# A change to a kernel

A Trainium2 kernel in raw Bass. Each change is traced through the code before it is run; then its result is given, and at the end why.

## The inputs

From the reference program:

~~~python
kernel_name = 'mk_prb_d1_jaxref_r8_59ca1d'
~~~

The reference program's inputs, by name, type and shape:

~~~text
L0_attn_x: float32 [4, 1024, 128]
L0_attn_Wq: float32 [128, 128]
L0_attn_bq: float32 [128]
L0_attn_Wk: float32 [128, 32]
L0_attn_bk: float32 [32]
L0_attn_Wv: float32 [128, 32]
L0_attn_bv: float32 [32]
L0_attn_Wo: float32 [128, 128]
L0_attn_bo: float32 [128]
L0_attn_g1: float32 [128]
L0_attn_b1: float32 [128]
L0_attn_Wf1: float32 [128, 512]
L0_attn_bf1: float32 [512]
L0_attn_Wf2: float32 [512, 128]
L0_attn_bf2: float32 [128]
L0_attn_g2: float32 [128]
L0_attn_b2: float32 [128]
L0_ffn_wqkv: float32 [2, 128, 1536]
L0_ffn_q_scale: float32 [2, 64]
L0_ffn_k_scale: float32 [2, 64]
L0_ffn_wo: float32 [2, 512, 128]
L0_ffn_ln_g: float32 [2, 128]
L0_ffn_ln_b: float32 [2, 128]
L0_ffn_w1: float32 [2, 128, 682]
L0_ffn_b1: float32 [2, 682]
L0_ffn_w2: float32 [2, 341, 128]
L0_ffn_b2: float32 [2, 128]
~~~

## The kernel

This version passes the check below. Parts that the changes do not touch are left out, as marked.

~~~python
from contextlib import ExitStack
import concourse.bass as bass
from concourse import mybir
F32 = mybir.dt.float32
F32R = mybir.dt.float32r
BF16 = mybir.dt.bfloat16
I32 = mybir.dt.int32
ALU = mybir.AluOpType
ACT = mybir.ActivationFunctionType
AX_X = mybir.AxisListType.X
P = 128
BATCH, T, D = 4, 1024, 128
TILES = T // P
CH = 512
CHUNKS = T // CH
TPC = CH // P
LAYERS = 2
A_KV, A_GRP, A_HD, A_WIN, A_FF = 4, 4, 8, 32, 4
B_H, B_HD, B_WIN = 8, 64, 64
B_QK = 2 * B_H * B_HD // P
# ... lines 21 to 24 left out
A_W = T // A_WIN // A_QUARTERS
# ... lines 26 to 31 left out
V_L = 19
(VL_G, VL_B, VL_B2, VL_QS, VL_B1) = (0, 1, 2, 3, 5)
VL_N = 11
V_N = V_L + LAYERS * VL_N
# ... lines 36 to 41 left out
USE0 = {}
_n = 0
for _name, _k in STAGES:
    USE0[_name] = _n
    _n += _k
RING = 4
def qk_use(l, c, k):
    return USE0[f"qk{l}{c}"] + (k if c == 0 or k < 4 else 4 + 2 * (k - 4))
def qk_tile(k):
    return (k + 4) % B_QK
# ... lines 52 to 57 left out
def program(nc, x, wa, wo, wf1, wf2, wvr, vec, wb, wob, w1, w2, tabs, ident, center, ones, sum_heads, cbf, out):
    ctx = ExitStack()
    with ctx:
        def sb(name, shape, dt=F32):
            return ctx.enter_context(nc.sbuf_tensor(name, shape, dt))
        def sem(name):
            return ctx.enter_context(nc.semaphore(name))
# ... lines 65 to 68 left out
        vec_s = sb("vec_s", [P, V_N])
# ... lines 70 to 74 left out
        tab_s = sb("tab_s", [P, 6, T])
        ident_s = sb("ident_s", [P, P])
        center_s = sb("center_s", [P, P])
        ones_s = sb("ones_s", [P, P])
        sum_s = sb("sum_s", [P, 2, 32])
        eps_s = sb("eps_s", [P, 1])
        inv_norm = sb("inv_norm", [P, CHUNKS, TPC, 4, 4])
# ... lines 82 to 97 left out
        with (nc.sbuf_tensor("qZ", [P, T // A_WIN, A_GRP, A_WIN], F32) as qZ, nc.sbuf_tensor("kD", [P, T], F32) as kD,
              nc.sbuf_tensor("O_sb", [P, 2, A_W, A_KV, A_HD], F32) as O_sb,
              nc.sbuf_tensor("OT", [P, TILES, P], F32) as OT, nc.sbuf_tensor("H_sb", [P, 2, CH], F32) as H_sb):
            pass
        qk = sb("qk", [P, B_QK, T])
        vB = sb("vB", [P, TILES, B_H * B_HD])
        vS = sb("vS", [P, TILES, B_H * B_HD])
        vbd = vS[:, 4:8, :].rearrange("p a (w g e) -> p (a w) g e", g=A_KV, e=2 * A_E)
        x_tok = vS[:, 2:4, :].rearrange("p a (t d) -> p (a t) d", d=D)
        hA = sb("hA", [P, T])
        oT = sb("oT", [P, 4, T])
        with nc.sbuf_tensor("a_prob", [P, 4, CH], F32) as a_prob, nc.sbuf_tensor("a_probT", [P, 4, CH], F32) as a_probT:
            pass
        with nc.sbuf_tensor("prob", [P, 2, 2, 4, P], F32) as prob, nc.sbuf_tensor("probT", [P, 2, 2, 4, P], F32) as probT:
            pass
        raw = sb("raw", [P, 4, CH])
        rot = sb("rot", [P, 4, CH])
        sq = sb("sq", [P, 4, CH])
        pc = sb("pc", [P, 2, CH])
        ps_ = sb("ps_", [P, 2, CH])
        pm = vS[:, TILES - 2:TILES, :]
        ss = vS[:, TILES - 2:TILES, :]
        rT = sb("rT", [24, 2, CH], BF16)
        a_rec = sb("a_rec", [P, A_KV, A_W])
        gel = pm
        stat = sb("stat", [P, TILES, 6])
        mv = sb("mv", [P, TILES, 2])
        nw = sb("nw", [P, 4, 64])
        rsp = sb("rsp", [P, 2, TPC, 24], BF16)
# ... lines 127 to 130 left out
        bank = ctx.enter_context(nc.psum_tensor("bank", [P, 8, 512], F32))
# ... lines 132 to 134 left out
        tab_b_in = sem("rotation_tables_b_loaded")
# ... lines 136 to 138 left out
        setup_v = sem("setup_vector")
        setup_p = sem("setup_pool")
        setup_mm = sem("setup_products")
        setup_link = sem("setup_step")
# ... lines 143 to 149 stand in the diff
        win_rec = sem("window_sums_inverted")
        win_norm = [sem("window_probs_scaled_vector"), sem("window_probs_scaled_pool")]
        win_turned = sem("window_probs_turned")
        win_laid = [sem("turned_probs_copied_vector"), sem("turned_probs_copied_scalar")]
        win_heads = sem("window_heads_ready")
        tok_norm = sem("tokens_normed")
# ... lines 156 to 161 stand in the diff
        sums_copied = sem("sums_of_squares_copied")
        sums_turned = sem("sums_of_squares_turned")
        rot_rdy = [sem(f"rows_exchanged{s}") for s in range(4)]
        rsp_rdy = sem("norms_split")
# ... lines 166 to 194 left out
        def cc(c):
            return slice(c * CH, (c + 1) * CH)
# ... lines 197 to 207 left out
        def linker(dve, semaphore):
            steps = [0]
            def link(ins):
                steps[0] += 1
                ins.then_inc(semaphore, 1)
                dve.wait_ge(semaphore, steps[0])
            return link
# ... lines 215 to 221 stand in the diff
            for _ in range(3):
                link(dve.tensor_tensor(t, y, y, ALU.mult))
                link(dve.scalar_tensor_tensor(s, t, -0.5, v, ALU.mult, ALU.mult))
                link(dve.scalar_tensor_tensor(y, s, 1.5, y, ALU.add, ALU.mult))
        def token_moments(dve, link):
            for t in range(TILES):
                ins = dve.bn_stats(stat[:, t, :], xn_tok[:, t, :])
            link(ins)
            for t in range(TILES):
# ... lines 231 to 243 left out
        with nc.Block() as block:
            @block.sync
            def _(sp):
                sp.dma_start(xn_tok[:, :, :], tokens(x, 0)).then_inc(first_x, 16)
# ... lines 248 to 267 left out
            def _(pe):
# ... lines 269 to 274 left out
                for j in range(A_GRP):
                    mm = pe.matmul(bank[:, 1, 0:1], wo_s[:, j, :], bias[:, V_BVR:V_BVR + 1],
# ... lines 277 to 279 left out
            def _(dve):
                dve.wait_ge(first_x, 16)
                link = linker(dve, setup_link)
# ... lines 283 to 302 left out
        def pair(br, c, k):
            return c * 2 + k if br < 0 else 4 + br * 16 + c * 8 + k
        def taken(eng, i):
            eng.wait_ge(drained[i % RING], i // RING + 1)
        def use_wait(eng, i):
            if i >= RING:
                eng.wait_ge(drained[i % RING], i // RING)
# ... lines 310 to 314 left out
        RAW0 = {0: 2, 1: 2 + 16 + 2}
        def on(l, t):
            return l * TILES + t
# ... lines 318 to 323 left out
        with nc.Fori(0, BATCH) as b:
            with nc.Block() as block:
                out_b = tokens(out, b)
                @block.sync
                def _(sp):
                    sp.wait_ge(tok_norm, TILES)
                    sp.wait_ge(mm_full, 4)
                    sp.dma_start(xn_tok[:, :, :], tokens(x, b + 1)).then_inc(next_in, 16)
                    for jb in range(LAYERS * CHUNKS * B_QK):
                        l, slot = jb // (CHUNKS * B_QK), jb % 4
                        sp.wait_ge(raw_rdy, RAW0[l] + jb % (CHUNKS * B_QK) + 1)
                        if jb >= 4:
# ... lines 336 to 351 stand in the diff
                        sp.wait_ge(out_rdy, c + 1)
                        sp.dma_start(out_b[:, c * TPC:(c + 1) * TPC, :],
                                     x_tok[:, c * TPC:(c + 1) * TPC, :]).then_inc(out_done, 16)
# ... lines 355 to 360 stand in the diff
                        pool.memset(vbd[64 * half:64 * half + 64, :, :, A_E * half + A_HD:A_E * half + A_HD + 1],
                                    1.0).then_inc(a_ones, 1)
                        pool.wait_ge(a_ones, half + 1)
                    for br in (-1, 0, 1):
                        for c in range(CHUNKS):
                            for k in range(2 if br < 0 else B_QK):
                                j = pair(br, c, k)
                                if br < 0:
# ... lines 369 to 382 stand in the diff
                            pool.wait_ge(win_rec, n + 1)
                            p = prob[:, t % 2, 1, :, :]
                            pool.tensor_tensor(p, p, wide(recb[:, t % 2, 1, :]), ALU.mult).then_inc(win_norm[1], 1)
                @block.tensor
                def _(pe):
                    def product(i, parts, signal=True):
                        use_wait(pe, i)
                        m = parts[0][0].shape[1]
                        n = parts[0][1].shape[1]
                        for q, (lhs, rhs) in enumerate(parts):
                            mm = pe.matmul(bank[0:m, i % RING, 0:n], lhs, rhs, start=(q == 0),
                                           stop=(q == len(parts) - 1))
                        mm.then_inc(mm_full, 1)
                    def group_scores(n, pieces):
                        if n == 0:
                            pe.wait_ge(sum_rdy, pair(-1, CHUNKS - 1, 0) + 1)
# ... lines 399 to 406 left out
                        for m in range(n, n + pieces):
                            pe.matmul(bank[:, m % 4, :], identb, amask[m < A_KV], start=True, stop=False,
                                      skip_group_check=True)
                        for w in range(A_W):
                            for m in range(n, n + pieces):
# ... lines 412 to 416 left out
                                mm = pe.matmul(bank[:, m % 4, n0:(w + 1) * 2 * A_WIN], qZ[r, q0 // A_WIN, :, :].rearrange("p j q -> p (j q)"),
                                               kD[r, k0:q0 + A_WIN], start=False, stop=(w == A_W - 1),
                                               skip_group_check=True)
                        mm.then_inc(a_scored, 1)
                    def group_turn(n):
# ... lines 422 to 424 left out
                        for m in range(4):
                            mm = pe.transpose(turn_bank[n % 2][:, m * P:(m + 1) * P], a_prob[:, n % 4, m * P:(m + 1) * P],
                                              ident_s[:, :])
                        mm.then_inc(a_turned, 1)
                    def group_weigh(n):
# ... lines 430 to 436 left out
                        for m in range(4):
                            mm = pe.matmul(head_bank[quarter % 2][32 * m:32 * m + 32, g * P:(g + 1) * P],
# ... lines 439 to 441 left out
                    def group_tokens(quarter):
                        pe.wait_ge(a_rows, quarter + 1)
                        for g in range(A_KV):
                            mm = pe.transpose(head_bank[quarter % 2][:, g * P:(g + 1) * P],
                                              H_sb[:, quarter % 2, g * P:(g + 1) * P], ident_s[:, :])
                        mm.then_inc(a_token, 1)
                    def group_back(quarter):
                        pe.wait_ge(a_even, quarter + 1)
                        for t in range(2):
                            mm = pe.transpose(head_bank[quarter % 2][:, t * P:(t + 1) * P],
# ... lines 452 to 467 left out
                    def group_out():
# ... lines 469 to 471 left out
                        for j in range(A_GRP):
                            for w in range(4):
                                r = slice(32 * w, 32 * w + 32)
                                mm = pe.matmul(bank[:, (u + w) % RING, 0:TILES * A_WIN], wo_s[r, j, :],
                                               OT[r, :, j * A_WIN:(j + 1) * A_WIN], start=(j == 0),
                                               stop=(j == A_GRP - 1), skip_group_check=True)
                                if j == A_GRP - 1:
                                    mm.then_inc(mm_full, 1)
                    def window_scores(l, t):
                        if t >= 2:
                            pe.wait_ge(win_exp, 2 * on(l, t - 1))
# ... lines 483 to 488 stand in the diff
                                      skip_group_check=True)
                        for h in range(4):
                            for half in range(2):
                                q0 = t * P + 64 * half
                                w = min(q0, B_WIN) + 64
                                for g in range(2):
                                    r = slice(64 * g, 64 * g + 64)
                                    mm = pe.matmul(dst[64 * half:64 * half + 64, g, (h + 1) * P - w:(h + 1) * P],
                                                   qk[r, h, q0:q0 + 64], qk[r, 4 + h, q0 + 64 - w:q0 + 64],
                                                   start=False, stop=(h == 3), skip_group_check=True)
                        mm.then_inc(win_scored, 1)
                    def window_turn(l, t):
                        for g in range(2):
                            pe.wait_ge(win_norm[g], on(l, t) + 1)
                            if on(l, t):
                                pe.wait_ge(win_laid[g], on(l, t))
                            for h in range(4):
                                mm = pe.transpose(turn_bank[g][:, h * P:(h + 1) * P], prob[:, t % 2, g, h, :],
                                                  ident_s[:, :])
                            mm.then_inc(win_turned, 1)
                    def window_weigh(l, t):
# ... lines 510 to 516 stand in the diff
                            for half in range(2):
                                for g in range(2):
                                    v = (vB if half else vS)[:, t, (2 * h + g) * B_HD:(2 * h + g + 1) * B_HD]
                                    mm = pe.matmul(head_bank[t % 2][64 * g:64 * g + 64,
                                                                    h * P + 64 * half:h * P + 64 * half + 64],
                                                   v, probT[:, t % 2, g, h, 64 * half:64 * half + 64],
                                                   start=True, stop=True, skip_group_check=True)
                        mm.then_inc(win_heads, 1)
                    def window_attention(l):
                        window_scores(l, 0)
                        for t in range(TILES):
                            if t + 1 < TILES:
                                window_scores(l, t + 1)
                            if t >= 2:
                                window_weigh(l, t - 2)
                            if t >= 1:
                                window_turn(l, t - 1)
                        window_weigh(l, TILES - 2)
                        window_turn(l, TILES - 1)
                        window_weigh(l, TILES - 1)
# ... lines 537 to 555 left out
                    for c in range(CHUNKS):
                        for w in range(2):
                            i = USE0["in"] + 2 * c + w
                            use_wait(pe, i)
                            if w:
                                pe.wait_ge(tok_norm, (c + 1) * TPC)
                            for tt in range(TPC):
                                t = c * TPC + tt
                                tok = (xn_tok if w == 0 else h_tok)[:, t, :]
                                mm = pe.transpose(bank[:, i % RING, tt * P:(tt + 1) * P], tok, ident_s[:, :])
                            mm.then_inc(mm_full, 1)
# ... lines 567 to 572 left out
                    for wp in range(T // (2 * A_WIN)):
                        for half in range(2):
                            at = (2 * wp + half) * A_WIN
                            mm = pe.matmul(head_bank[0][64 * half:64 * half + 64, wp * 32:(wp + 1) * 32],
                                           hTz[:, at:at + 2 * A_WIN], wa_s[:, WA_V:WA_V + 32], start=True, stop=True,
                                           skip_group_check=True)
                    mm.then_inc(a_val, 1)
                    attention()
                    group_out()
                    layernorm("a_ln", lambda c: aT[:, cc(c)],
                              lambda c: [taken(pe, USE0["a_wo"] + w) for w in range(4)])
                    pe.wait_ge(late_in, 16 * 4)
                    for l in range(LAYERS):
# ... lines 586 to 600 stand in the diff
                            for tt in range(TPC):
                                mm = pe.transpose(bank[0:24, 6 + c, tt * 64:(tt + 1) * 64].bitcast(BF16),
                                                  rsp[:, c, tt, :], identb)
                            mm.then_inc(rt_full, 1)
                        def spread_norms(c, tiles):
                            pe.wait_ge(rt_rdy, l * CHUNKS + c + 1)
                            for k in tiles:
                                product(norm_use(l, c, k), [(seln[:, k * P:(k + 1) * P], rT[:, c, :])])
                        for c in range(CHUNKS):
                            pe.wait_ge(shift_rdy, l * 4 + c + 1)
                            for k in range(B_QK):
                                u, at = qk_use(l, c, k), qk_tile(k) * P
                                product(u, [(wb_s[:, l, at:at + P], hT[:, cc(c)])])
                                if k == 5:
                                    sum_squares(c, 0)
                                if c and k == 3:
                                    turn_norms(0)
                                if c and k >= 4:
                                    spread_norms(0, (k - 4,))
                            if l == 0 and c == 0:
                                ln_mean("a_ln")
# ... lines 622 to 631 stand in the diff
                        for c in range(CHUNKS):
                            pe.wait_ge(on_rdy, on(l, (c + 1) * TPC))
                            product(USE0[f"wo{l}"] + c, [(wob_s[:, l, f, :], oT[:, f, cc(c)]) for f in range(4)])
                        a_hidden(l, 0)
                        layernorm(f"ln{l}", lambda c: hT[:, cc(c)],
# ... lines 637 to 640 left out
                        def mlp_hidden(c, tiles):
                            pe.wait_ge(hn_rdy, (l + 1) * CHUNKS + c + 1)
# ... lines 643 to 657 left out
                    for c in range(CHUNKS):
# ... lines 659 to 661 left out
                        for tt in range(TPC):
                            t = c * TPC + tt
                            mm = pe.transpose(bank[:, i % RING, tt * P:(tt + 1) * P], aT[:, t * P:(t + 1) * P],
# ... lines 665 to 667 left out
                def _(act):
                    def attention():
# ... lines 670 to 673 left out
                        def lay(n):
# ... lines 675 to 677 left out
                            act.activation(a_probT[:, n % 4, :], turn_bank[n % 2], ACT.Copy).then_inc(a_laid, 1)
                        def rows(quarter):
                            act.wait_ge(a_heads, A_KV * (quarter + 1))
                            act.activation(H_sb[:, quarter % 2, :], head_bank[quarter % 2], ACT.Copy).then_inc(a_rows, 1)
                        def keep(quarter):
                            act.wait_ge(a_back, quarter + 1)
                            act.activation(OT[:, 2 * quarter:2 * quarter + 2, :],
                                           head_bank[quarter % 2][:, 0:2 * P].rearrange("p (t q) -> p t q", t=2),
                                           ACT.Copy).then_inc(a_kept, 1)
# ... lines 687 to 695 left out
                    def window_probs(l, t):
                        act.wait_ge(win_max, on(l, t) + 1)
                        if on(l, t) >= 2:
                            act.wait_ge(win_turned, 2 * (on(l, t) - 1))
                        for g in range(2):
                            for h in range(4):
                                ins = act.activation(prob[:, t % 2, g, h, :], s_bank[t % 2][:, g, h * P:(h + 1) * P],
                                                     ACT.Exp, bias=negb[:, t % 2, g, h:h + 1],
                                                     scale=query_norm(t)[:, h, g:g + 1],
                                                     accum_out=sumb[:, t % 2, g, h:h + 1])
                            ins.then_inc(win_exp, 1)
                    def window_lay(l, t):
                        act.wait_ge(win_turned, 2 * on(l, t) + 2)
                        if on(l, t) >= 2:
                            act.wait_ge(win_heads, on(l, t) - 1)
                        act.activation(probT[:, t % 2, 1, :, :], turn_bank[1].rearrange("p (h q) -> p h q", h=4),
                                       ACT.Copy).then_inc(win_laid[1], 1)
                    def window_out(l, t):
                        act.wait_ge(win_heads, on(l, t) + 1)
                        act.activation(oT[:, :, t * P:(t + 1) * P],
                                       head_bank[t % 2].rearrange("p (f q) -> p f q", f=4), ACT.Copy).then_inc(on_rdy, 1)
                    def window_attention(l):
                        for t in range(TILES):
                            window_probs(l, t)
                            if t >= 2:
                                window_out(l, t - 2)
                            if t >= 1:
                                window_lay(l, t - 1)
                        window_out(l, TILES - 2)
                        window_lay(l, TILES - 1)
                        window_out(l, TILES - 1)
# ... lines 727 to 730 left out
                    def layernorm(name):
                        for c in range(CHUNKS):
                            i = USE0[name] + c
                            centred, square, _, _ = ln_buffers(name, c)
                            act.wait_ge(mm_full, i + 1)
                            act.activation(centred, bank[:, i % RING, :], ACT.Copy).then_inc(raw_rdy, 1)
                            act.activation(square, bank[:, i % RING, :], ACT.Square).then_inc(drained[i % RING], 1)
                    def ln_root(name):
# ... lines 739 to 743 left out
                        for c in range(CHUNKS):
                            taken(act, u + c)
                            _, _, log, root = ln_buffers(name, c)
                            act.activation(root, log, ACT.Exp, scale=-0.5).then_inc(rstd_rdy, 1)
                    def a_hidden(c, half):
                        for q in range(2):
                            i, f = USE0[f"a_hid{c}{half}"] + q, 2 * half + q
                            act.wait_ge(mm_full, i + 1)
                            act.activation(oT[:, f, cc(c)], bank[:, i % RING, :], ACT.Gelu,
                                           bias=bias[:, V_BF1 + f:V_BF1 + f + 1]).then_inc(drained[i % RING], 1)
                    for c in range(CHUNKS):
                        for w in range(2):
                            i = USE0["in"] + 2 * c + w
                            act.wait_ge(mm_full, i + 1)
                            act.activation(xc(c) if w == 0 else hT[:, cc(c)], bank[:, i % RING, :], ACT.Copy)\
                               .then_inc(drained[i % RING], 1)
                    def apart(c):
                        act.wait_ge(sum_rdy, pair(-1, c, 1) + 1)
# ... lines 762 to 768 left out
                    for half in range(2):
                        r = slice(64 * half, 64 * half + 64)
                        act.activation(vbd[r, :, :, A_E * half:A_E * half + A_HD],
                                       head_bank[0][r, :].rearrange("p (w g d) -> p w g d", g=A_KV, d=A_HD),
                                       ACT.Copy).then_inc(a_vlaid, 1)
                    apart(1)
# ... lines 775 to 780 stand in the diff
                               .then_inc(rt_rdy, 1)
                        for c in range(CHUNKS):
                            for k in range(B_QK):
                                i, j = qk_use(l, c, k), pair(l, c, k)
# ... lines 785 to 808 stand in the diff
                                act.activation(vB[:, t, :], bank[:, i % RING, :], ACT.Copy)\
                                   .then_inc(drained[i % RING], 1)
                        copy_norms(1)
                        window_attention(l)
# ... lines 813 to 816 left out
                        for c in range(CHUNKS):
                            for f, (s, w) in enumerate(HID_T):
                                i = ffn_use(l, c, 2 * f + 1)
                                n = (l * CHUNKS + c) * 3 + f
                                act.wait_ge(mm_full, i + 1)
# ... lines 822 to 825 left out
                                act.activation(gel[0:w, n % 2, :], bank[0:w, i % RING, :], ACT.Gelu,
                                               bias=bias[0:w, bc:bc + 1]).then_inc(drained[i % RING], 1)
                @block.vector
                def _(dve):
                    link = linker(dve, v_link)
                    def rotate(br, c, k, i, ct, st):
                        j = pair(br, c, k)
                        A = br < 0
                        if j >= 2:
                            dve.wait_ge(sum_rdy, j - 1)
                        if A:
                            bq, bqr = (V_BQ, V_BQR) if k else (V_BK, V_BKR)
                            dve.wait_ge(mm_full, i + 1)
                            dve.scalar_tensor_tensor(pc[:, j % 2, :], bank[:, i % RING, :], bias[:, bq:bq + 1], ct,
                                                     ALU.add, ALU.mult).then_inc(drained[i % RING], 1)
                            dve.wait_ge(mm_full, i + 2)
                            dve.scalar_tensor_tensor(ps_[:, j % 2, :], bank[:, (i + 1) % RING, :],
# ... lines 843 to 853 stand in the diff
                            if n % pieces == 0:
                                dve.wait_ge(a_scored, n // pieces + 1)
                            s_ = bank[:, n % 4, :].rearrange("p (w k) -> p w k", w=A_W)
                            link(dve.tensor_reduce(a_max[:, n % 4, :], s_, AX_X, ALU.max))
# ... lines 858 to 862 left out
                        def even(quarter):
# ... lines 864 to 868 left out
                            dve.tensor_tensor(O_sb[:, quarter % 2, :, :, :].rearrange("p w g d -> p g w d"),
                                              o[:, :, :, 0:A_HD],
                                              a_rec[:, :, :].unsqueeze(3).to_broadcast([P, A_KV, A_W, A_HD]),
                                              ALU.mult).then_inc(a_even, 1)
# ... lines 873 to 880 left out
                    def window_maxima(l, t):
                        dve.wait_ge(win_scored, on(l, t) + 1)
                        if on(l, t) >= 2:
                            dve.wait_ge(win_exp, 2 * (on(l, t) - 1))
                        b_ = negb[:, t % 2, :, :]
                        link(dve.tensor_reduce(b_, s_bank[t % 2].rearrange("p g (h k) -> p g h k", h=4),
                                               AX_X, ALU.max, negate=True))
                        dve.tensor_tensor(b_, b_, query_norm(t).rearrange("p h g -> p g h"), ALU.mult).then_inc(win_max, 1)
                    def window_lay(l, t):
                        dve.wait_ge(win_turned, 2 * on(l, t) + 1)
                        if on(l, t) >= 2:
                            dve.wait_ge(win_heads, on(l, t) - 1)
                        dve.tensor_copy(probT[:, t % 2, 0, :, :], turn_bank[0].rearrange("p (h q) -> p h q", h=4))\
                           .then_inc(win_laid[0], 1)
                    def window_scale(l, t):
                        n = on(l, t)
                        dve.wait_ge(win_exp, 2 * n + 1)
                        link(dve.reciprocal(recb[:, t % 2, 0, :], sumb[:, t % 2, 0, :]))
                        p = prob[:, t % 2, 0, :, :]
                        dve.tensor_tensor(p, p, wide(recb[:, t % 2, 0, :]), ALU.mult).then_inc(win_norm[0], 1)
                        dve.wait_ge(win_exp, 2 * n + 2)
# ... lines 902 to 910 stand in the diff
                                window_lay(l, t - 1)
                            window_scale(l, t)
                        window_lay(l, TILES - 1)
                    def layernorm(name):
                        for c in range(CHUNKS):
                            dve.wait_ge(raw_rdy, RAWLN[name] + c + 1)
                            dve.wait_ge(rstd_rdy, ln_n(name, c) + 1)
                            if name == "a_ln":
                                dst, centred, root = hA[:, cc(c)], oT[:, 0, cc(c)], oT[:, 3, cc(c)]
                            else:
                                dst, centred, root = hT[:, cc(c)], raw[:, c, :], ps_[:, c, :]
                            dve.tensor_tensor(dst, centred, root, ALU.mult).then_inc(hn_rdy, 1)
                    def shift(c):
                        dve.tensor_copy(hT[0:64, cc(c)], xT[0:64, 1 + c * CH:1 + (c + 1) * CH])
                        dve.tensor_copy(hT[64:128, cc(c)], xT[64:128, c * CH:(c + 1) * CH]).then_inc(shift_rdy, 1)
                    for t in range(TILES):
                        dve.tensor_scalar(h_tok[:, t, :], xn_tok[:, t, :], xn_stat[:, t, 0:1], xn_stat[:, t, 1:2],
                                          ALU.subtract, ALU.mult).then_inc(tok_norm, 1)
                    u = USE0["a_proj"]
                    def apart(c):
                        dve.wait_ge(sum_rdy, pair(-1, c, 1) + 1)
# ... lines 932 to 942 left out
                    for c in range(CHUNKS):
                        shift(c)
                    for w in range(4):
                        i = USE0["a_wo"] + w
                        dve.wait_ge(mm_full, i + 1)
                        dst, src = (z.rearrange("p (t w q) -> p t w q", w=4, q=A_WIN)[:, :, w, :]
                                    for z in (aT[:, :], xT[:, 1:1 + T]))
                        dve.scalar_tensor_tensor(dst, bank[:, i % RING, 0:TILES * A_WIN].rearrange("p (t q) -> p t q", t=TILES),
                                                 bias[:, V_BO:V_BO + 1], src, ALU.add, ALU.add)\
                           .then_inc(drained[i % RING], 1)
# ... lines 953 to 963 stand in the diff
                            link(dve.tensor_copy(part[0], y))
                            link(dve.tensor_tensor(r_, y, part[0], ALU.subtract))
                            link(dve.tensor_copy(part[1], r_))
                            dve.tensor_tensor(part[2], r_, part[1], ALU.subtract).then_inc(rsp_rdy, 1)
                        def scale(c, tiles):
                            for k in tiles:
                                i = norm_use(l, c, k)
                                dve.wait_ge(sum_rdy, pair(l, c, k) + 1)
                                dve.wait_ge(mm_full, i + 1)
                                z = qk[:, qk_tile(k), cc(c)]
                                dve.tensor_tensor(z, bank[:, i % RING, :], z, ALU.mult)\
                                   .then_inc(drained[i % RING], 1)
                        for c in range(CHUNKS):
                            for k in range(B_QK):
                                if c and k == 0:
                                    norms(0)
                                if c and k >= 4:
                                    scale(0, (k - 4,))
                                r = 2 if k < 4 else 0
                                rotate(l, c, k, qk_use(l, c, k), tab_s[:, r, cc(c)], tab_s[:, r + 1, cc(c)])
# ... lines 984 to 993 stand in the diff
                            dve.tensor_tensor(xc(c), bank[:, i % RING, :], xc(c), ALU.add)\
                               .then_inc(drained[i % RING], 1)
                            taken(dve, i)
                            shift(c)
                        if l == 0:
                            dve.wait_ge(next_in, 16)
                            norm_tokens(dve, link)
                        else:
                            keep_moments(dve, link)
                        i = USE0[f"a_out{l}"]
                        dve.wait_ge(mm_full, i + 1)
                        dve.scalar_tensor_tensor(aT[:, cc(l)], bank[:, i % RING, :], vec_s[:, V_BF2:V_BF2 + 1],
                                                 aT[:, cc(l)], ALU.add, ALU.add).then_inc(drained[i % RING], 1)
                        layernorm(f"ln{l}")
                        def gated(c, tiles):
                            for f in tiles:
# ... lines 1010 to 1012 left out
                                dve.wait_ge(mm_full, i + 1)
                                taken(dve, i + 1)
                                bc = vl + VL_B1 + f
                                dve.scalar_tensor_tensor(oT[0:w, f, cc(c)], bank[0:w, i % RING, :],
                                                         bias[0:w, bc:bc + 1], gel[0:w, n % 2, :], ALU.add,
                                                         ALU.mult).then_inc(drained[i % RING], 1)
                        def mlp_sum(c):
                            i = ffn_use(l, c, 6)
                            dve.wait_ge(mm_full, i + 1)
# ... lines 1022 to 1035 left out
                    for c in range(CHUNKS):
                        i = USE0["out"] + c
                        dve.wait_ge(mm_full, i + 1)
                        tt = slice(c * TPC, (c + 1) * TPC)
# ... lines 1040 to 1074 left out
    for part in range(2):
# ... lines 1076 to 1159 left out
~~~

## The check

Each version is built for the chip and then run in the instruction-level simulator with its race detector on. The run must end, and the outputs must be finite and agree with the reference within bounds. A version can fail by a data race, a semaphore race, a deadlock, NaN or inf, wrong values, a read of memory that it has not written, or a refusal by the build. The simulator fills memory that was never written with NaN and refuses most reads of bytes that still belong to an earlier tile. The race detector takes semaphore waits and drains, with what follows from them, as order. Queue order serves between TensorE's matmuls and transposes, except in the row-tile case below; on another engine it does not order a compute instruction's write after an earlier compute instruction's read, whatever the distance. It also counts as data races, when nothing orders them, two engines on one PSUM bank and 32-partition quadrant, reads included; two matmuls from different row tiles of one tiling mode into one bank and quadrant; and two Pool instructions in which different Q7 cores both read or both write the same 16 partitions, the cores being counted from each operand's start partition. A wait on an engine's compute instruction covers its earlier compute instructions. Most reads of SBUF or PSUM bytes last written under another tensor's name are refused, padding included.

## Change 1, to the kernel above

~~~diff
--- before.py
+++ after.py
@@ -143,7 +143,7 @@
         first = s_load.num
         x_in = sem("x_loaded")
         next_in = sem("next_x_loaded")
-        v_shifted = sem("values_shifted")
+        v_shifted = [sem(f"values_shifted{t}") for t in range(TILES)]
         win_scored = sem("window_scores_ready")
         win_max = sem("window_maxima_ready")
         win_exp = sem("window_probs_ready")
@@ -156,6 +156,7 @@
         mm_full = sem("product_ready")
         drained = [sem(f"bank{b}_drained") for b in range(RING)]
         raw_rdy = sem("raw_copied")
+        squared = sem("squares_ready")
         prod_rdy = sem("rotary_products")
         sum_rdy = sem("rotated")
         ss_done = sem("squares_summed")
@@ -215,7 +216,7 @@
         def inv_root(dve, link, src, c, op, n, root=None):
             v, y, t, s = (nw[:, r, 0:n] for r in range(4))
             if root is not None:
-                v, t, s = (z.rearrange("p (a e) -> p a e", e=4) for z in (v, t, s))
+                v, t, s = (z.rearrange("p (a e) -> p a e", e=root.shape[-1]) for z in (v, t, s))
                 y = root
             link(dve.tensor_scalar(v, src, c, None, op))
             link(dve.tensor_scalar(y.bitcast(I32), v.bitcast(I32), -0.5, float(0x5F3759DF), ALU.mult, ALU.add))
@@ -336,16 +337,17 @@
                             sp.wait_ge(prod_rdy, jb - 3)
                         for r in range(2):
                             sp.dma_start(rot[r::2, slot, :], raw[1 - r::2, slot, :]).then_inc(rot_rdy[slot], 16)
-                        if jb % B_QK == B_QK - 1:
-                            c = jb // B_QK % CHUNKS
-                            for t in range(c * TPC, (c + 1) * TPC):
+                        if jb // B_QK % CHUNKS:
+                            k = jb % B_QK
+                            for t in range(TPC, TILES) if k == B_QK - 1 else (k,) if k < TPC else ():
                                 taken(sp, values_use(l, t))
-                            if l:
-                                sp.wait_ge(win_heads, on(l, 0))
-                            t0, t1 = c * TPC, (c + 1) * TPC
-                            sp.dma_start(vS[64:128, t0:t1, :], vB[0:64, t0:t1, :]).then_inc(v_shifted, 16)
-                            u1 = min(t1, TILES - 1)
-                            sp.dma_start(vS[0:64, t0 + 1:u1 + 1, :], vB[64:128, t0:u1, :]).then_inc(v_shifted, 16)
+                                if t == TPC:
+                                    sp.wait_ge(sums_turned, 3 * l + 3)
+                                if l:
+                                    sp.wait_ge(win_heads, on(l, 0))
+                                sp.dma_start(vS[64:128, t, :], vB[0:64, t, :]).then_inc(v_shifted[t], 16)
+                                if t + 1 < TILES:
+                                    sp.dma_start(vS[0:64, t + 1, :], vB[64:128, t, :]).then_inc(v_shifted[t + 1], 16)
                     sp.wait_ge(win_heads, LAYERS * TILES)
                     sp.dma_start(x_tok[:, :, :], tokens(x, b)).then_inc(x_in, 16)
                     for c in range(CHUNKS):
@@ -355,6 +357,13 @@
                     sp.wait_ge(out_done, 16 * CHUNKS)
                 @block.gpsimd
                 def _(pool):
+                    def exchanged(l, c, k):
+                        j = pair(l, c, k)
+                        jb = j - 4
+                        pool.wait_ge(rot_rdy[jb % 4], 32 * (jb // 4 + 1))
+                        pool.wait_ge(sum_rdy, j - 1)
+                        pool.tensor_tensor(ps_[:, j % 2, :], rot[:, jb % 4, :],
+                                           tab_s[:, 3 if k < 4 else 1, cc(c)], ALU.mult).then_inc(prod_rdy, 1)
                     pool.memset(vbd[:, :, :, :], 0.0).then_inc(a_zero, 1)
                     pool.wait_ge(a_zero, 1)
                     for half in range(2):
@@ -369,14 +378,21 @@
                                     taken(pool, USE0["a_proj"] + c * 4 + 2 * k)
                                     taken(pool, USE0["a_proj"] + c * 4 + 2 * k + 1)
                                     dst = sq[:, c, :] if k else kD[:, cc(c)]
-                                else:
-                                    pool.wait_ge(prod_rdy, j - 4 + 1)
-                                    dst = qk[:, qk_tile(k), cc(c)]
-                                if br == 0 and c == 0 and k == 0:
-                                    pool.wait_ge(mm_full, USE0["a_wo"] + 4)
-                                elif br > 0 and c == 0 and k == 0:
-                                    pool.wait_ge(win_scored, on(br, 0))
-                                pool.tensor_tensor(dst, pc[:, j % 2, :], ps_[:, j % 2, :],
+                                    pool.tensor_tensor(dst, pc[:, j % 2, :], ps_[:, j % 2, :],
+                                                       ALU.add).then_inc(sum_rdy, 1)
+                                    continue
+                                if c == 0 and k == 0:
+                                    if br:
+                                        pool.wait_ge(win_scored, on(br, 0))
+                                    else:
+                                        pool.wait_ge(mm_full, USE0["a_wo"] + 4)
+                                        pool.wait_ge(tab_b_in, 16)
+                                    exchanged(br, 0, 0)
+                                if k + 1 < B_QK or c + 1 < CHUNKS:
+                                    exchanged(br, c + (k + 1) // B_QK, (k + 1) % B_QK)
+                                pool.wait_ge(prod_rdy, j - 4 + 1)
+                                taken(pool, qk_use(br, c, k))
+                                pool.tensor_tensor(qk[:, qk_tile(k), cc(c)], pc[:, j % 2, :], ps_[:, j % 2, :],
                                                    ALU.add).then_inc(sum_rdy, 1)
                         for t in range(TILES if br >= 0 else 0):
                             n = on(br, t)
@@ -483,6 +499,8 @@
                         elif t == 0:
                             for i in range(USE0[f"wo{l}"] - RING, USE0[f"wo{l}"]):
                                 taken(pe, i)
+                        if t % TPC == 0:
+                            pe.wait_ge(sum_rdy, pair(l, t // TPC, B_QK - 1) + 1)
                         dst = s_bank[t % 2]
                         for g in range(2):
                             pe.matmul(dst[:, g, :], identb, wmask[t == 0], start=True, stop=False,
@@ -510,7 +528,7 @@
                         for g in range(2):
                             pe.wait_ge(win_laid[g], on(l, t) + 1)
                         taken(pe, values_use(l, t))
-                        pe.wait_ge(v_shifted, 32 * (l * CHUNKS + t // TPC + 1))
+                        pe.wait_ge(v_shifted[t], (32 if t else 16) * (l + 1))
                         if on(l, t) >= 2:
                             pe.wait_ge(on_rdy, on(l, t) - 1)
                         for h in range(4):
@@ -586,15 +604,19 @@
                         def sum_squares(c, part):
                             for m in range(4):
                                 k = 4 * part + m
-                                taken(pe, qk_use(l, c, k))
-                                mm = pe.matmul(bank[32 * m:32 * m + 32, 4 + c, :], sum_s[:, part, :], sq[:, m, :],
-                                               start=(part == 0), stop=(part == 1), skip_group_check=True)
+                                pe.wait_ge(squared, pair(l, c, k) - 3)
+                                alone = c == 1
+                                mm = pe.matmul(bank[32 * m:32 * m + 32, 4 + (c and not part), :], sum_s[:, part, :],
+                                               sq[:, m, :], start=(alone or part == 0), stop=(alone or part == 1),
+                                               skip_group_check=True)
                             mm.then_inc(ss_done, 1)
-                        def turn_sums(c):
-                            pe.wait_ge(sums_copied, l * CHUNKS + c + 1)
+                        def turn_sums(n):
+                            pe.wait_ge(sums_copied, l * 3 + n + 1)
+                            if n == 2:
+                                pe.wait_ge(rsp_rdy, l * CHUNKS + 1)
                             for tt in range(TPC):
-                                mm = pe.transpose(bank[:, 4 + c, tt * P:(tt + 1) * P],
-                                                  ss[:, c, tt * P:(tt + 1) * P], ident_s[:, :])
+                                mm = pe.transpose(bank[:, 4 + n % 2, tt * P:(tt + 1) * P],
+                                                  ss[:, n % 2, tt * P:(tt + 1) * P], ident_s[:, :])
                             mm.then_inc(sums_turned, 1)
                         def turn_norms(c):
                             pe.wait_ge(rsp_rdy, l * CHUNKS + c + 1)
@@ -622,10 +644,15 @@
                             for tt in range(TPC):
                                 t = c * TPC + tt
                                 product(USE0[f"v{l}{c}"] + tt, [(hT[:, t * P:(t + 1) * P], wb_s[:, l, 1024:1536])])
-                                if tt == 0:
+                                if c == 0 and tt == 0:
                                     sum_squares(c, 1)
-                                if tt == 1:
-                                    turn_sums(c)
+                                if c == 0 and tt == 1:
+                                    turn_sums(0)
+                                if c and tt == 0:
+                                    turn_sums(1)
+                                if c and tt == 1:
+                                    sum_squares(c, 1)
+                        turn_sums(2)
                         turn_norms(1)
                         spread_norms(1, range(4))
                         window_attention(l)
@@ -775,6 +802,9 @@
                     attention()
                     layernorm("a_ln")
                     for l in range(LAYERS):
+                        def copy_sums(n):
+                            act.wait_ge(ss_done, l * 4 + n + 2)
+                            act.activation(ss[:, n % 2, :], bank[:, 4 + n % 2, :], ACT.Copy).then_inc(sums_copied, 1)
                         def copy_norms(c):
                             act.wait_ge(rt_full, l * CHUNKS + c + 1)
                             act.activation(rT[:, c, :], bank[0:24, 6 + c, 0:256].bitcast(BF16), ACT.Copy)\
@@ -785,24 +815,25 @@
                                 jb = j - 4
                                 act.wait_ge(mm_full, i + 1)
                                 if jb >= 4:
-                                    act.wait_ge(prod_rdy, jb - 3)
+                                    act.wait_ge(rot_rdy[jb % 4], 32 * (jb // 4))
                                 g = V_L + l * VL_N + VL_QS + qk_tile(k) // 4
                                 act.activation(raw[:, jb % 4, :], bank[:, i % RING, :], ACT.Identity,
                                                scale=vec_s[:, g:g + 1]).then_inc(raw_rdy, 1)
                                 if jb >= 4:
                                     act.wait_ge(ss_done, jb // 4)
-                                act.activation(sq[:, jb % 4, :], bank[:, i % RING, :], ACT.Square)\
-                                   .then_inc(drained[i % RING], 1)
+                                act.activation(sq[:, jb % 4, :], bank[:, i % RING, :], ACT.Square).then_inc(squared, 1)
                                 if c and k == 3:
                                     copy_norms(0)
                             if l == 0 and c == 0:
                                 ln_root("a_ln")
+                            if c:
+                                copy_sums(1)
                             for tt in range(TPC):
                                 i, t = USE0[f"v{l}{c}"] + tt, c * TPC + tt
-                                if tt == 0:
-                                    act.wait_ge(ss_done, (l * CHUNKS + c + 1) * 2)
-                                    act.activation(ss[:, c, :], bank[:, 4 + c, :], ACT.Copy)\
-                                       .then_inc(sums_copied, 1)
+                                if c == 0 and tt == 0:
+                                    copy_sums(0)
+                                if c and tt == 2:
+                                    copy_sums(2)
                                 act.wait_ge(mm_full, i + 1)
                                 if l:
                                     act.wait_ge(win_heads, on(l, 0))
@@ -843,11 +874,10 @@
                                                      bias[:, bqr:bqr + 1], st, ALU.add, ALU.mult)\
                                .then_inc(drained[(i + 1) % RING], 1)
                         else:
-                            jb = j - 4
-                            dve.wait_ge(raw_rdy, RAW0[br] + c * 8 + k + 1)
-                            dve.tensor_tensor(pc[:, j % 2, :], raw[:, jb % 4, :], ct, ALU.mult)
-                            dve.wait_ge(rot_rdy[jb % 4], 32 * (jb // 4 + 1))
-                            dve.tensor_tensor(ps_[:, j % 2, :], rot[:, jb % 4, :], st, ALU.mult).then_inc(prod_rdy, 1)
+                            qs = V_L + br * VL_N + VL_QS + qk_tile(k) // 4
+                            dve.wait_ge(squared, j - 3)
+                            dve.scalar_tensor_tensor(pc[:, j % 2, :], bank[:, i % RING, :], vec_s[:, qs:qs + 1], ct,
+                                                     ALU.mult, ALU.mult).then_inc(drained[i % RING], 1)
                     RAWLN = {"a_ln": 0, "ln0": 2 + 16, "ln1": 2 + 16 + 2 + 16}
                     def attention():
                         def maximum(n, pieces):
@@ -902,9 +932,11 @@
                         if n >= 2:
                             dve.wait_ge(win_norm[1], n - 1)
                         dve.reciprocal(recb[:, t % 2, 1, :], sumb[:, t % 2, 1, :]).then_inc(win_rec, 1)
-                    def window_attention(l):
+                    def window_attention(l, norms):
                         window_maxima(l, 0)
                         for t in range(TILES):
+                            if t == 1:
+                                norms(2)
                             if t + 1 < TILES:
                                 window_maxima(l, t + 1)
                             if t >= 1:
@@ -953,11 +985,14 @@
                     dve.wait_ge(tab_b_in, 16)
                     for l in range(LAYERS):
                         vl = V_L + l * VL_N
-                        def norms(c):
-                            dve.wait_ge(sums_turned, l * CHUNKS + c + 1)
-                            y = inv_norm[:, c, :, :, :].rearrange("p t k e -> p (t k) e")
-                            inv_root(dve, link, bank[:, 4 + c, :].rearrange("p (t e) -> p t e", e=32)[:, :, 0:4], 1e-24,
-                                     ALU.max, 64, y)
+                        def norms(n):
+                            dve.wait_ge(sums_turned, l * 3 + n + 1)
+                            c, e0, e1 = ((0, 0, 4), (1, 0, 2), (1, 2, 4))[n]
+                            y = inv_norm[:, c, :, :, e0:e1].rearrange("p t k e -> p (t k) e")
+                            inv_root(dve, link, bank[:, 4 + n % 2, :].rearrange("p (t e) -> p t e", e=32)[:, :, e0:e1],
+                                     1e-24, ALU.max, 16 * (e1 - e0), y)
+                            if n == 2:
+                                return
                             y = inv_norm[:, c, :, :, 0:2]
                             r_ = nw[:, 2, 0:32].rearrange("p (t k e) -> p t k e", t=TPC, k=4)
                             part = [rsp[:, c, :, 8 * m:8 * (m + 1)].rearrange("p t (k e) -> p t k e", k=4) for m in range(3)]
@@ -984,10 +1019,8 @@
                             if l == 0 and c == 0:
                                 layernorm("a_ln")
                         norms(1)
-                        for k in range(4, B_QK):
-                            dve.wait_ge(sum_rdy, pair(l, 1, k) + 1)
                         scale(1, range(4))
-                        window_attention(l)
+                        window_attention(l, norms)
                         for c in range(CHUNKS):
                             i = USE0[f"wo{l}"] + c
                             dve.wait_ge(mm_full, i + 1)
~~~

### Trace

1. Hunks in order.
- `v_shifted` becomes one semaphore per tile, and `squared` is new.
- `inv_root` takes its `e` from `root`.
- SP shifts values tile by tile during c=1.
- Pool gains `exchanged` (rot × table into `ps_`, `prod_rdy`), run one step ahead of the add, and the add gains `taken`.
- `window_scores` waits on `sum_rdy` at t=0 and t=4, and `window_weigh` waits on `v_shifted[t]`.
- `sum_squares` for c=1 splits over banks 5 (part 0) and 4 (part 1). `turn_sums` and `copy_sums` take n=0,1,2.
- ScalarE squares now signal `squared`, and raw reuse waits on `rot_rdy`.
- VectorE `rotate` reads PSUM with a scale and drains the bank.
- `norms(2)` moves into window attention at t==1, and VectorE's waits for query sums go.

2. `squared` counts. `pair(0,0,0)`=4 gives `j - 3`=1, the first square. j=11 gives 8 and j=35 gives 32, the last of 2×16. ScalarE's raw copy and square both read the bank before the signal; VectorE reads it only after `squared` and then increments `drained`. PE's `use_wait` follows `drained`. No two engines meet on a ring bank.

3. Raw and rot slots. At jb=4 ScalarE waits `rot_rdy[0]`≥32, both DMAs of jb=0; at jb=15, `rot_rdy[3]`≥96, the DMAs of jb=11. VectorE no longer reads raw in `rotate`. SP overwrites rot slot jb%4 after `prod_rdy`≥jb-3, which is Pool's product of jb-4. The two DMAs on one semaphore are waited for by their full total, and the next pair starts only after Pool has consumed this one.

4. `ps_` and `pc`. `exchanged` for j waits `sum_rdy`≥j-1, so add j-2, the previous reader of slot j%2, is complete. j=4 waits 3, covering A's j=2. For l=1, j=20 writes `ps_[0]`, which `ln0` used as root; `rot_rdy` there follows raw, the product and hT, hence VectorE's earlier reads. `pc` has the `sum_rdy` wait in `rotate`. The add waits `taken(pool, qk_use(...))` for pc and `prod_rdy`≥j-3 for `ps_`.

5. Does Pool's look-ahead deadlock? Add j waits for raw j+1. At c=0, k=7 it needs raw of c=1, k=0. That needs the four value products, whose ring slots need rotates k=4..7; of Pool's adds rotate 7 needs only those through add 5, which needs exchange 6. It proceeds. At c=1, k=4, ScalarE's square waits `ss_done`≥3, issued by PE after product k=5 (use 6). That needs use 2 drained, by rotate 2, needing add 0. Norm use 5 needs use 1 and `rt_rdy`; the latter follows `copy_norms(0)` at k=3, `turn_norms(0)` and `norms(0)`, which needs only `sums_turned`≥1. Use 7 needs rotate 3, which VectorE issues before `scale(0, (0,))`. No cycle.

6. `ss_done` is 4 per layer: c0p0, c0p1, c1p0, c1p1. `copy_sums(n)` waits 2, 3, 4 and reads banks 4, 5, 4, which match the writers. `sum_squares(1,1)` overwrites bank 4 with the first turned sums: `norms(0)` read them before its `rsp_rdy`, and PE waited on that in `turn_norms(0)` at c=1, k=3. `ss` slot 0 is rewritten after `ss_done`=4, later on PE than `turn_sums(0)`. `turn_sums(1)` waits `sums_copied`≥2 and `turn_sums(2)` waits ≥3, in order with ScalarE's copies. Each lone part has start and stop, so it holds no stale sum.

7. Shapes. `norms(1)` uses e 0:2 and n=32; `rearrange(..., e=2)` gives [P,16,2]. The source slice of bank 5 is [P,16,2], and y merges t (stride 16) with k (stride 4). `norms(2)` takes 2:4 from bank 4. k<4 (part 0) gives keys, spread from e 0:2, and part 1 gives queries. `sum_s` columns are not printed; the old spread of 0:2 to keys supports this split. The new `scalar_tensor_tensor` has one PSUM tensor input and an SBUF pointer scalar, which is legal.

8. Shifts. Tile 0 gets one DMA (16 per layer), tiles 1..7 two. Tile 4's early half is issued at k=3, while `ss` is vS tiles 6 and 7. SP waits `sums_turned`≥3l+3 before t=4, so tile 6, first touched by t=5's second DMA, is free. vbd tile 4 at l=0 is overwritten only after values drained behind attention on PE. For l=1, `win_heads`≥8 covers layer 0's value reads on PE. PE's `wait_ge(v_shifted[t], ...)` takes each tile's full total.

9. Removed `sum_rdy` waits on VectorE. Scores for t=0 wait pair(l,0,7)+1 and `taken` for the last four ring uses, the scaled keys of c=1. t=4 waits pair(l,1,7)+1, covering chunk-1 queries. Pool finishes these adds before its window work, from rotates already issued. VectorE's `scale(1, ...)` still waits for its own keys.

10. `norms(2)` reads bank 4 at VectorE t==1, after `window_scale(l, 0)`. PE's `window_turn(l, 0)` can run once `win_norm` is met, so is bank 4 `turn_bank[0]`? The lines defining `turn_bank` and `head_bank` are left out. Scores of A use banks 0..3, so the two pairs share 4..7. If the turn banks were 4 and 5, the transpose would meet this read unordered, a PSUM race. If the head banks are 4 and 5, the first writer is `window_weigh(l, 0)`, which waits `win_laid[0]`≥on(l,0)+1, signalled by `window_lay(l, 0)`, behind the linked `norms(2)`. The printed lines do not settle this. Placement just ahead of that lay fits the second layout.

11. Does `norms(2)` disturb users of `inv_norm`? It writes chunk 1's e 2:4. ScalarE at t<4 reads chunk 0, and its t=4 use waits `win_max`, issued after. Layer 0's reads precede layer 1's writes through `win_exp`. `nw` is VectorE's alone, and every link waits.

12. Forecast. Counts, slots and cycles close. The riskiest access is the late read of bank 4 in `norms(2)`, closed by `pe.wait_ge(win_laid[g], on(l, t) + 1)` if the head banks hold bank 4. The remaining risk is a PSUM race under the other hidden layout. A pass is expected.

Verdict before the run: it passes the check (chance of passing: 72 in 100).

### Result

The version failed with a data race.

~~~text
RaceCondition: Single-core race (core 0)
WRITE(prob) without proper synchronization with prior op READ(raw) that updates rows_exchanged3 to 112, but this WRITE only waited on rows_exchanged3 >= 96. The prior op is SDMA packets on HWDGE queue of SP (qSPDynamicHW) engines 0,1,2,3,4,5,6,7,8,9,10,11,12,13,14,15 (#49 on engine 0).
Prior Instruction I-346 :  SP DMACopy wait:S[rotary_products]>=12 out=[dt.float32@rot_set+1536:[[4096, 64], [1, 512]]] in=[dt.float32@raw_set+3584:[[4096, 64], [1, 512]]] queue=qSPDynamicHW mode=Copy oob_is_err=True cce_op=AluOpType.bypass single_packet=False ant_dge_precooked=False  update:S[rows_exchanged3]+=16
Current Instruction I-2718 : ACT Activation out=[dt.float32@prob_set+1536:[[2048, 128], [1, 128]], dt.float32@sumb_set+12:[[16, 128], [1, 1]]] in=[dt.float32@bank_set+1536:[[4096, 128], [1, 128]], dt.float32@negb_set+12:[[16, 128], [1, 1]], dt.float32@inv_norm_set+19:[[128, 128], [1, 1]], 0] func=ActivationFunctionType.Exp 
~~~

## Trying a fix

The reader is the first of the two DMAs of jb=15, l=0: `rot_rdy[3]` goes from 96 to 112, and its `rotary_products`>=12 is `jb - 3`. It reads `raw` slot 3. The writer is `window_probs(0, 1)`, g=1, h=0, at `prob` element 1536. `prob` likely shares `raw`'s bytes, as both are laid out from the same point. Formerly `rotate` waited `rot_rdy` on VectorE, so `win_max` carried it. The change moved that wait to Pool's `exchanged`. The last `rotate`, j=19, waits `sum_rdy`>=18: adds through j=17 and the look-ahead exchange of j=18, so jb=14. Only jb=15 stays open; layer 1 has the same gap at jb=31. ScalarE's 96 is its own reuse wait at jb=15. The writer needs both last DMAs: `rot_rdy[3]`>=128*(l+1) at t=1. Waiting there keeps early scores free of the last add. `probT` in slot 3 already follows Pool through `win_norm[1]`.

~~~diff
--- before.py
+++ after.py
@@ -723,4 +723,6 @@
                     def window_probs(l, t):
                         act.wait_ge(win_max, on(l, t) + 1)
+                        if t == 1:
+                            act.wait_ge(rot_rdy[3], 128 * (l + 1))
                         if on(l, t) >= 2:
                             act.wait_ge(win_turned, 2 * (on(l, t) - 1))
~~~

Slot 3 takes four pairs per layer at 32 each, so 128 and 256 are its full totals, and later pairs need ScalarE's later copies. The DMAs need only raw copies and Pool products issued before, so no cycle arises. Slots 0 to 2 are already ordered through `sum_rdy`>=18. The main risk is a second fault that this one hid, above all the late read of bank 4 in `norms(2)`, whose bank layout is left out. Chance of passing: 77 in 100.

The patched version failed with a data race.

~~~text
PsumBankConflict: PSUM bank conflict (core 0): PE WRITE(bank) and the earlier DVE READ(bank) both use PSUM bank 4, partitions 0-31, and nothing orders them: the earlier instruction is DVE instruction #222 and engine PE is only synchronized with DVE instructions through #220. Two engines may not access one 2048-byte PSUM bank within the same 32-partition quadrant at the same time, reads included and whether or not their bytes overlap (here partitions 0-127 on DVE and 0-127 on PE): the bank is one single-ported RAM per partition and the hardware does not arbitrate. On trn2 the NEFF runs to completion and NRT reports TRAINIUM_NC_ERROR_TYPE_PSUM_COLLISION (NRT_EXEC_COMPLETED_WITH_ERR, code 1004), a colliding read can return corrupted data and a colliding Activation or DVE write is mostly dropped; measured for every pairing of a PE write, an Activation read or write and a DVE read or write in one block, clean across quadrants and across banks. Order the two with a semaphore wait, or put them on different banks. (neuron-cc's scheduler fences such pairs, in a pass concourse does not run; Ti
~~~

### A second try, on top of the first

The first fault is gone: the new message names PSUM bank 4, not `rows_exchanged3`. Another fault that it hid now shows, the case step 10 left open. The order is: `window_scale(l, 0)` on VectorE ends with the multiply that signals `win_norm[0]` and the reciprocal that signals `win_rec`; `norms(2)` then reads bank 4. PE's `window_turn(l, 0)` waits `win_norm[0]` before its g=0 transposes into `turn_bank[0]`. That fits the message: #220 the multiply, #221 the reciprocal, #222 the late read. `turn_bank[0]` is then likely bank 4. The change's `if t == 1:` places the read too late. With the bank and PE's waits left as they are, the read must precede the multiply behind `win_norm[0]`. Running `norms(2)` at t=0 supplies that through the existing wait, after `window_maxima(l, 0)`, in both layers. Bank 5's reader, `norms(1)`, is already earlier.

~~~diff
--- before.py
+++ after.py
@@ -938,5 +938,5 @@
                         window_maxima(l, 0)
                         for t in range(TILES):
-                            if t == 1:
+                            if t == 0:
                                 norms(2)
                             if t + 1 < TILES:
~~~

`win_norm[0]` of tile 0 is now signalled after every linked step of `norms(2)`, so PE's g=0 transposes follow the bank 4 read. PE issues `turn_sums(2)` before the first scores, and it depends on nothing in window attention, so no cycle arises. `nw` stays in VectorE order, and `inv_norm` gets only chunk 1 entries, earlier than before. What remains is a third hidden race or a left-out line. Chance of passing: 85 in 100.

The patched version passed the check.

The pass confirms that both places are ordered in the simulator; it was not run on a chip. The first hunk ran alone and the first message did not return; the second hunk was not run without the first. The patch cures both faults. Bank 4 for `turn_bank[0]` stays inferred. Tile 0's scaling and tile 1's maxima now wait for `norms(2)`; a call just before `window_scale(l, 0)` would spare those maxima. "The DMAs need only raw copies" is false: SP issues jb=15's after its earlier `taken(sp, values_use(l, t))` waits.

## Why change 1 failed

A compute instruction's write must be ordered after an earlier DMA's read of the same bytes, and here the full completion count is the evidence. Before the change VectorE's own `dve.wait_ge(rot_rdy[jb % 4], 32 * (jb // 4 + 1))` supplied it for `window_probs`, and the loop of `sum_rdy` waits ahead of `window_attention(l)` covered it again.

A chip has the hazard too: the Trainium skill's DMA page makes the full completion count the evidence of landed data, and in the failing version ScalarE's write follows no wait for it: Pool's `exchanged` waits for it, but nothing carries that wait to the write. A late exchange would read probabilities; visible damage depends on timing (not run).

The second rule is that of PSUM: two engines on one bank and quadrant need an order, reads included, and a signal does not cover what its engine issues after it. Before the change every read of the sums preceded window attention.

The trace in hindsight. Step 9 went wrong. It took up the removed loop `dve.wait_ge(sum_rdy, pair(l, 1, k) + 1)` and asked only whether the `qk` values were ready for the scores. "Pool finishes these adds before its window work" orders Pool, while `window_probs` runs on ScalarE and waits only for `win_max` and the slot's turns.

Step 3 followed `raw` and `rot` only against their own reuse. It noted that VectorE no longer reads `raw`, but not that its wait had gone too, and no step visited the allocation `as prob`, followed by `raw = sb("raw", [P, 4, CH])`. Equal sizes and the closed `with` suggest the overlay.

Step 12's "Counts, slots and cycles close" was therefore false. Step 10 asked the right question about bank 4 and named the race that the second run reported, but leaned to the layout under which the read would be safe. Placing the read ahead of tile 0's scaling, as the patched version does, is safe under either layout that step weighed.

To carry over. When a change removes a wait or moves a buffer's last reader to another engine, queue or later point, list every tensor that shares those bytes through a closed `with` allocation, or that PSUM bank, and check that the next writer waits for the last DMA's full count, for the last read, or for something that follows from it.
